# A change to a kernel

A Trainium2 kernel in Tile. Each change is traced through the code before it is run; then its result is given, and at the end why.

## The inputs

The reference program's inputs, by name, type and shape:

~~~text
x: float32 [1, 384, 192, 192]
L0_conv_w_qkv: float32 [1152, 384]
L0_conv_b_qkv: float32 [1152]
L0_conv_w_dw: float32 [1152, 1, 3, 3]
L0_conv_b_dw: float32 [1152]
L0_conv_w_proj: float32 [384, 384]
L0_conv_b_proj: float32 [384]
L0_conv_temperature: float32 [8, 1, 1]
L0_conv_a1: float32 [1]
L0_conv_a2: float32 [1]
L0_conv_a3: float32 [1]
L0_conv_a4: float32 [1]
L1_conv_w0: float32 [384, 1, 13, 13]
L1_conv_w1: float32 [384, 1, 5, 5]
L1_conv_w2: float32 [384, 1, 7, 7]
L1_conv_w3: float32 [384, 1, 5, 5]
L1_conv_w4: float32 [384, 1, 3, 3]
L1_conv_w5: float32 [384, 1, 3, 3]
L1_conv_w6: float32 [384, 1, 3, 3]
L1_conv_bn0: float32 [4, 384]
L1_conv_bn1: float32 [4, 384]
L1_conv_bn2: float32 [4, 384]
L1_conv_bn3: float32 [4, 384]
L1_conv_bn4: float32 [4, 384]
L1_conv_bn5: float32 [4, 384]
L1_conv_bn6: float32 [4, 384]
~~~

## The kernel

This version passes the check below. Parts that the changes do not touch are left out, as marked.

~~~python
from contextlib import ExitStack
import concourse.bass as bass
import concourse.tile as tile
from concourse import mybir
from concourse._compat import with_exitstack
F32 = mybir.dt.float32
AF = mybir.ActivationFunctionType
ALU = mybir.AluOpType
AX = mybir.AxisListType
PSUM = bass.MemoryType.PSUM
DRAM = bass.MemoryType.DRAM
P = 128
C = 384
NJ = C // P
H = W = 192
HW = H * W
HS = WS = 96
NG = 32
HEADS = 8
CH = C // HEADS
NPR = HEADS // 2
KEEP = (CH // 2, CH * 2 // 3, CH * 3 // 4, CH * 4 // 5)
BRANCHES = ((5, 1), (7, 1), (5, 2), (3, 3), (3, 4), (3, 5))
K0 = 13
PAD = K0 // 2
NS = 112
UQ = 4
MR = H // UQ
BR, BC = 8, 16
NT, NBQ = H // BR, W // BC
# ... lines 31 to 34 left out
ME = MR // NE
TE = NT // NE
WP = W + 16
ZS = 24 * BC
AV_BLOCKS = [
# ... lines 40 to 50 left out
def tile_attn_then_large_kernel_conv(ctx: ExitStack, tc: tile.TileContext, a: dict, out: bass.AP):
    nc = tc.nc
    x = a["x"]
    const = ctx.enter_context(tc.tile_pool(name="const", bufs=1))
    dram = ctx.enter_context(tc.tile_pool(name="dram", bufs=1, space=DRAM))
    sums = dram.tile([C, HS * WS], F32, name="sums")
    pds = [dram.tile([2, P, HS // 2 * WS], F32, name=f"pd{j}") for j in range(NJ)]
    zds = [dram.tile([P, UQ * 32, ZS], F32, name=f"zd{j}") for j in range(NJ)]
    KX = BC - 1 + K0 + 32 - K0
    wfd = dram.tile([C, KX * K0], F32, name="wfd")
    ident = const.tile([P, P], F32, name="ident")
# ... lines 62 to 67 left out
    def rsqrt(pool, v, eps, name, least=None):
        shape = list(v.shape)
        ve = pool.tile(shape, F32, name=f"{name}_ve")
        if least is None:
            nc.vector.tensor_scalar(ve, v, eps, None, ALU.add)
        else:
            nc.vector.tensor_scalar(ve, v, least, None, ALU.max)
        sd = pool.tile(shape, F32, name=f"{name}_sd")
        nc.scalar.activation(sd, ve, AF.Sqrt)
        r = pool.tile(shape, F32, name=f"{name}_r")
        nc.vector.reciprocal(r, sd)
        t = pool.tile(shape, F32, name=f"{name}_t")
        nc.vector.tensor_mul(t, r, r)
        nc.vector.tensor_mul(t, t, ve)
        nc.vector.tensor_scalar(t, t, -0.5, 1.5, ALU.mult, ALU.add)
        nc.vector.tensor_mul(r, r, t)
        return r
    def group_stats(pool, psum, mv, name):
        ps = psum.tile([NG, 1], F32, tag="gs", name=f"{name}_ps")
# ... lines 87 to 92 left out
        pb = psum.tile([P, NJ, 1], F32, tag="gs", name=f"{name}_pb")
# ... lines 94 to 101 left out
        pv = psum.tile([NG, 1], F32, tag="gs", name=f"{name}_pv")
# ... lines 103 to 107 left out
        sb = pool.tile([NG, 2], F32, name=f"{name}_sb")
# ... lines 109 to 112 left out
        pc = psum.tile([P, NJ, 2], F32, tag="gs", name=f"{name}_pc")
# ... lines 114 to 122 left out
    gn0 = const.tile([P, NJ, 2], F32, name="gn0")
    mv0 = const.tile([P, NJ, 2], F32, name="mv0")
    with (
        tc.tile_pool(name="s1", bufs=1) as s1,
        tc.tile_pool(name="sx", bufs=4) as sx,
        tc.tile_pool(name="s_ps", bufs=2, space=PSUM) as s_ps,
    ):
        stats = s1.tile([P, NJ, HW // 512, 6], F32, name="stats")
        FB = 4608
        for j in range(NJ):
            for b in range(HW // FB):
                xt = sx.tile([P, FB], F32, name=f"xs_{j}_{b}", tag="xs")
# ... lines 135 to 142 left out
        scale = rsqrt(s1, bn[:, :, 3, :], 1e-5, "bn")
        nc.vector.tensor_mul(scale, scale, bn[:, :, 0, :])
        sh = s1.tile([P, NJ, 7], F32, name="sh")
        nc.vector.tensor_mul(sh, bn[:, :, 2, :], scale)
        nc.vector.tensor_sub(sh, bn[:, :, 1, :], sh)
        nc.vector.tensor_reduce(shift, sh, AX.X, ALU.add)
        wf = s1.tile([P, NJ, KX, K0], F32, name="wf")
        nc.gpsimd.memset(wf, 0.0)
        wbs = []
        for i, (k, _) in enumerate(((K0, 1),) + BRANCHES):
# ... lines 153 to 156 left out
            wbs.append(wb)
        c0 = BC - 1
        for j in range(NJ):
            nc.vector.tensor_scalar(wf[:, j, c0 : c0 + K0, :], wbs[0][:, j], scale[:, j, 0:1], None, ALU.mult)
            for i, (k, r) in enumerate(BRANCHES):
                o = PAD - r * (k - 1) // 2
                n = r * (k - 1) + 1
                zv = wf[:, j, c0 + o : c0 + o + n : r, o : o + n : r]
                nc.vector.scalar_tensor_tensor(zv, wbs[i + 1][:, j], scale[:, j, i + 1 : i + 2], zv, ALU.mult, ALU.add)
        nc.gpsimd.dma_start(
            out=wfd.rearrange("(j p) s -> p j s", p=P), in_=wf.rearrange("p j x y -> p j (x y)")
        )
        for j in range(NJ):
            nc.vector.bn_aggr(mv0[:, j, :], stats[:, j].rearrange("p n s -> p (n s)"))
        nc.vector.tensor_copy(gn0, in_one(group_stats(s1, s_ps, mv0, "g0")))
    mv1 = const.tile([P, NJ, 2], F32, name="mv1")
    pre = const.tile([P, NJ, 2], F32, name="pre")
    bpj = const.tile([P, NJ], F32, name="bpj")
    quarter = const.tile([P, NJ], F32, name="quarter")
    ctx_z, ctx_bd, ctx_l1 = ExitStack(), ExitStack(), ExitStack()
    with ExitStack() as ctx_v:
        vpool = ctx_v.enter_context(tc.tile_pool(name="vpool", bufs=1))
        NM = 3 * NJ
# ... lines 180 to 515 stand in the diff
            tc.tile_pool(name="b1_ps", bufs=2, space=PSUM) as b1_ps,
        ):
            nc.sync.dma_start(out=bpj, in_=a["b_proj"])
            stats = b1.tile([P, NJ, NBB, 6], F32, name="stats_s")
            def load_sums(b):
                sm = bx.tile([P, NJ, NBK], F32, tag="sm", name=f"sm_{b}")
                nc.sync.dma_start(
                    out=sm, in_=sums[:, b * NBK : (b + 1) * NBK].rearrange("(j p) n -> p j n", p=P)
                )
                return sm
            with tc.manual_schedule():
                sms = [load_sums(b) for b in range(2)]
                for b in range(NBB):
                    if b + 2 < NBB:
                        sms.append(load_sums(b + 2))
                    pss = []
                    for i in range(NJ):
                        ps = b1_ps.tile([P, NBK], F32, tag=f"av{i}", name="av")
                        js = AV_BLOCKS[i]
                        for j in js:
                            nc.tensor.matmul(
                                ps,
                                lhsT=bd[:, j, i * P : (i + 1) * P],
                                rhs=v[:, j, b * RB : (b + 1) * RB, :].rearrange("p r w -> p (r w)"),
                                start=(j == js[0]),
                                stop=(j == js[-1]),
                            )
                        pss.append(ps)
# ... lines 544 to 547 left out
                    sm = sms.pop(0)
# ... lines 549 to 554 left out
            nc.vector.reciprocal(t, gn0[:, :, 0])
            nc.vector.tensor_scalar(quarter, t, 0.25, None, ALU.mult)
            nc.vector.tensor_mul(t, t, gn0[:, :, 1])
            nc.vector.tensor_sub(pre[:, :, 0], bpj, t)
            nc.vector.tensor_mul(t, mvs[:, :, 1], quarter)
            nc.vector.tensor_mul(t, t, quarter)
# ... lines 561 to 567 stand in the diff
        l1a = ctx_l1.enter_context(tc.tile_pool(name="l1a", bufs=1, side="right"))
        d1 = ctx_l1.enter_context(tc.tile_pool(name="d1", bufs=1, side="right"))
        d_ps = ctx_l1.enter_context(tc.tile_pool(name="d_ps", bufs=1, space=PSUM))
        l_ps = ctx_l1.enter_context(tc.tile_pool(name="l_ps", bufs=4, space=PSUM))
        par = l1.tile([P, KK, NJ, 2], F32, name="par")
        edge = l1.tile([P, 2, KK, NJ, 2], F32, name="edge")
        cb = l1.tile([P, C], F32, name="cb")
        xn, xp = [], []
        def patches(pool, i):
            t = pool.tile([P, ME + 1, WP], F32, name=f"xn{i}")
            nc.gpsimd.memset(t, 0.0)
            xn.append(t)
            t = pool.tile([P, CC, NQ, NBQ], F32, name=f"xp{i}")
            nc.gpsimd.memset(t, 0.0)
            xp.append(t)
        patches(l1, 0)
        mask = l1.tile([P, UQ, BC], F32, name="mask")
        nc.vector.tensor_copy(mask, ident.rearrange("p (u c) -> p u c", u=UQ)[:, :, PAD : PAD + BC])
        sdb = l1.tile([P, C], F32, name="sdb")
        inside = d1.tile([P, 2], F32, name="inside")
        nc.vector.tensor_reduce(inside[:, 0:1], ident.rearrange("p (a e) -> p e a", e=NE)[:, 1:NE], AX.XY, ALU.add)
# ... lines 589 to 591 left out
        idv = ident.rearrange("p (k c) -> p k c", c=CC)
        def derive(i, stats):
# ... lines 594 to 596 left out
            yield
            yield
# ... lines 599 to 607 left out
            js = range(max(0, i - 1), i + 1)
            for j in js:
# ... lines 610 to 614 left out
                ps = d_ps.tile([P, 2, P], F32, tag="gs", name=f"shp{j}")
# ... lines 616 to 632 left out
                        pp = d_ps.tile([P, KK, NJ * 2], F32, tag="gs", name="pp")
# ... lines 634 to 647 left out
        raws, ups, taps = {}, {}, {}
# ... lines 649 to 652 left out
        def load_rows(k):
# ... lines 654 to 659 left out
            j, kk = divmod(k, KK)
            pd = pds[j]
            for u in range(UQ):
                o = x.offset + k * CC * HW + (u - 2) * W
                rows = ME * UQ * W
# ... lines 665 to 686 left out
        def load_taps(k):
            wt = taps[k] = rotate("wt", k, [P, CC, ZS], 3)
            j, kk = divmod(k, KK)
# ... lines 690 to 701 left out
        def normalize1(k, i):
            j, kk = divmod(k, KK)
            raw, t = raws[k], xn[k % 2]
            m0, m1, pr = ((1, ME, par), (0, 1, edge[:, 0]), (ME, ME + 1, edge[:, 1]))[i]
            nc.scalar.activation(
# ... lines 707 to 709 left out
                bias=pr[:, kk, j, 1:2],
                scale=pr[:, kk, j, 0:1],
            )
        def arrange(k, n=ME):
            t, d = xn[k % 2], xp[k % 2]
            for s0, n in [(ME, 1)] + [(g, n) for g in range(0, ME, n)]:
                row = t[:, s0, :]
                at = d[:, :, 1 + s0, :]
# ... lines 718 to 726 left out
        def convolve(k, c, co):
            wt, d = taps[k], xp[k % 2]
            ps = l_ps.tile([P, NT, NBQ], F32, tag="conv", name="conv")
            for g in range(NGR):
                o = (NGR - 1 - g) * UQ * BC
                nc.tensor.matmul(
                    ps,
# ... lines 734 to 739 left out
            nc.scalar.activation(co[:, c], ps, AF.Identity, bias=cb[:, cc : cc + 1])
        def finish(k, co, lo):
            o = lo.tile([P, TE, 2, W], F32, tag="o", name=f"o_{k}")
            at, of = o[:, 0], co[:, :, 0, :]
            nc.vector.transpose(
                bass.AP(at.tensor, at.offset, [list(at.ap[0]), [2 * W, TE], [BC, NBQ], [W, 2], [1, BC]]),
                bass.AP(
                    of.tensor,
                    of.offset,
                    [list(of.ap[0]), [NBQ, TE], [1, NBQ], [NT * NBQ, CC], [TE * NBQ, NE]],
                ),
            )
            for u in range(UQ):
                nc.gpsimd.dma_start(
                    out=bass.AP(
                        out.tensor,
                        out.offset + k * CC * HW + 2 * u * W,
                        [[ME * UQ * W, CC * NE], [BR * W, TE], [1, 2 * W]],
                    ),
                    in_=o[u * 32 : (u + 1) * 32].rearrange("p t y w -> p t (y w)"),
                )
        running = []
        def advance():
            for g in list(running):
# ... lines 764 to 775 stand in the diff
                def load_sum(n):
                    i, b = divmod(n, NBB)
                    smj[n] = by.tile([P, NBK], F32, tag="smj", name=f"smj_{n}", bufs=5)
                    nc.sync.dma_start(out=smj[n], in_=sums[i * P : (i + 1) * P, b * NBK : (b + 1) * NBK])
                for n in range(4):
                    load_sum(n)
                for n in range(NJ * NBB):
                    i, b = divmod(n, NBB)
                    if n + 4 < NJ * NBB:
                        load_sum(n + 4)
                    if b == 0 and i > 0:
                        running.append(derive(i - 1, stats1))
                    advance()
                    ps = b2_ps.tile([P, NBK], F32, tag="pj", name="pj")
                    for j in range(NJ):
                        nc.tensor.matmul(
                            ps,
                            lhsT=wp[:, j, i * P : (i + 1) * P],
# ... lines 794 to 797 left out
                    pj = by.tile([P, 2, RB // 2, WS], F32, tag="pjs", name="pjs")
                    nc.scalar.activation(
                        pj.rearrange("p y r w -> p r y w"),
                        ps.rearrange("p (r y w) -> p r y w", y=2, w=WS),
                        AF.Identity,
                        bias=bpj[:, i : i + 1],
# ... lines 804 to 832 left out
    with (
        tc.tile_pool(name="l2", bufs=1) as l2,
        tc.tile_pool(name="more", bufs=1) as more,
        tc.tile_pool(name="lo", bufs=2) as lo,
    ):
        pools["more"] = more
        with tc.manual_schedule():
# ... lines 840 to 846 left out
            last = None
            for k in range(NK):
# ... lines 849 to 867 left out
                last = co
# ... lines 869 to 897 left out
    rows = np.zeros((NG, 2, NS), f)
# ... lines 899 to 911 left out
~~~

## The check

Each version is built for the chip and then run in the instruction-level simulator with its race detector on. The run must end, and the outputs must be finite and agree with the reference within bounds. A version can fail by a data race, a semaphore race, a deadlock, NaN or inf, wrong values, a read of memory that it has not written, or a refusal by the build. The simulator fills memory that was never written with NaN and refuses most reads of bytes that still belong to an earlier tile. Tile gives a tile its slot at its first write; tiles of one tag take their slots in the order in which the code first writes them, while other ready work may be reordered; a deadlock over slots is found when the kernel is built.

## Change 1, to the kernel above

~~~diff
--- before.py
+++ after.py
@@ -180,336 +180,399 @@
         R = 4
         NB = HS // R
         SR = 2
+        P2 = 2 * CH
+        NEG = -(2.0**127)
         v = vpool.tile([P, NJ, HS, WS], F32, name="v")
         ssq = vpool.tile([P, 2 * NJ, NB], F32, name="ssq")
-        with tc.tile_pool(name="gram", bufs=1, space=PSUM) as gps:
-            gram = gps.tile([2 * CH, NPR, 2 * CH], F32, name="gram")
-            with (
-                tc.tile_pool(name="a2", bufs=1) as a2,
-                tc.tile_pool(name="ax", bufs=4) as ax,
-                tc.tile_pool(name="aw", bufs=1) as aw,
-                tc.tile_pool(name="qkvps", bufs=2, space=PSUM) as qkvps,
-                tc.tile_pool(name="trps", bufs=2, space=PSUM) as trps,
-                tc.tile_pool(name="jps", bufs=1, space=PSUM) as jps,
-            ):
-                wq = a2.tile([P, NJ, 3 * C], F32, name="wq")
-                nc.sync.dma_start(out=wq, in_=a["wqkvT"].rearrange("(j p) o -> p j o", p=P))
-                bq = a2.tile([P, NM], F32, name="bq")
-                nc.scalar.dma_start(out=bq, in_=a["b_qkv"])
-                wd = a2.tile([P, NM, 9], F32, name="wd")
-                nc.scalar.dma_start(out=wd, in_=a["w_dw"].rearrange("(m p) t -> p m t", p=P))
-                bdw = a2.tile([P, NM], F32, name="bdw")
-                nc.scalar.dma_start(out=bdw, in_=a["b_dw"])
-                gap = a2.tile([P, 7 * BC], F32, name="gap")
-                nc.gpsimd.memset(gap, 0.0)
-                def clear(n):
-                    j, n = divmod(n, 2 * UQ)
-                    u, below = divmod(n, 2)
-                    o, k = ((4 + u + K0) * BC, 7 - u) if below else (0, 4 + u)
-                    zd = zds[j]
-                    nc.gpsimd.dma_start(
-                        out=bass.AP(
-                            zd.tensor, zd.offset + u * 32 * ZS + o, [[UQ * 32 * ZS, P], [ZS, 32], [1, k * BC]]
-                        ),
-                        in_=gap[:, : k * BC].unsqueeze(1).to_broadcast([P, 32, k * BC]),
+        ctx_a, ctx_qk = ExitStack(), ExitStack()
+        gps = ctx_a.enter_context(tc.tile_pool(name="gram", bufs=1, space=PSUM))
+        gram = gps.tile([2 * CH, NPR, 2 * CH], F32, name="gram")
+        a2 = ctx_a.enter_context(tc.tile_pool(name="a2", bufs=1))
+        ax = ctx_a.enter_context(tc.tile_pool(name="ax", bufs=4))
+        aw = ctx_a.enter_context(tc.tile_pool(name="aw", bufs=1))
+        qkvps = ctx_a.enter_context(tc.tile_pool(name="qkvps", bufs=2, space=PSUM))
+        a1 = ctx_qk.enter_context(tc.tile_pool(name="a1", bufs=1))
+        trps = ctx_qk.enter_context(tc.tile_pool(name="trps", bufs=2, space=PSUM))
+        jps = ctx_qk.enter_context(tc.tile_pool(name="jps", bufs=1, space=PSUM))
+        zp = ctx_z.enter_context(tc.tile_pool(name="zp", bufs=1, side="right"))
+        wqk = a1.tile([P, NJ, 2 * C], F32, name="wqk")
+        wv = a2.tile([P, NJ, C], F32, name="wv")
+        wqkv = a["wqkvT"].rearrange("(j p) o -> p j o", p=P)
+        nc.sync.dma_start(out=wqk, in_=wqkv[:, :, : 2 * C])
+        nc.sync.dma_start(out=wv, in_=wqkv[:, :, 2 * C :])
+        bq = a2.tile([P, NM], F32, name="bq")
+        nc.scalar.dma_start(out=bq, in_=a["b_qkv"])
+        wd = a2.tile([P, NM, 9], F32, name="wd")
+        nc.scalar.dma_start(out=wd, in_=a["w_dw"].rearrange("(m p) t -> p m t", p=P))
+        bdw = a2.tile([P, NM], F32, name="bdw")
+        nc.scalar.dma_start(out=bdw, in_=a["b_dw"])
+        gap = a2.tile([P, 7 * BC], F32, name="gap")
+        nc.gpsimd.memset(gap, 0.0)
+        def clear(n):
+            j, n = divmod(n, 2 * UQ)
+            u, below = divmod(n, 2)
+            o, k = ((4 + u + K0) * BC, 7 - u) if below else (0, 4 + u)
+            zd = zds[j]
+            nc.gpsimd.dma_start(
+                out=bass.AP(
+                    zd.tensor, zd.offset + u * 32 * ZS + o, [[UQ * 32 * ZS, P], [ZS, 32], [1, k * BC]]
+                ),
+                in_=gap[:, : k * BC].unsqueeze(1).to_broadcast([P, 32, k * BC]),
+            )
+        pool_t = []
+        for m in range(NM):
+            pt = (a1 if m < 2 * NJ else a2).tile([P, R + 2, WS + 2], F32, name=f"pooled{m}")
+            nc.gpsimd.memset(pt, 0.0)
+            pool_t.append(pt)
+        def rows(b):
+            k0 = 1 if b == 0 else 0
+            return k0, R - k0, R - k0 + (1 if b == NB - 1 else 0)
+        xts, accs = {}, {}
+        def load(B, sb):
+            row0 = (B % NB * R + sb * SR) * 2
+            xt = ax.tile([P, NJ, 2 * SR * W], F32, tag="xt", name=f"xt_{B}_{sb}")
+            nc.sync.dma_start(
+                out=xt,
+                in_=x[:, row0 * W : (row0 + 2 * SR) * W].rearrange("(j p) n -> p j n", p=P),
+            )
+            xts[B, sb] = xt
+        def normalize(B, sb, j):
+            xt = xts[B, sb]
+            nc.scalar.activation(xt[:, j], xt[:, j], AF.Identity, bias=gn0[:, j, 1:2], scale=gn0[:, j, 0:1])
+        def add_up(B, sb, j):
+            if (sb * NJ + j < 4) != (B < NB):
+                return
+            xv = xts[B, sb][:, j].rearrange("p (r y w x) -> p r y w x", r=SR, y=2, x=2)
+            t = aw.tile([P, SR, WS], F32, tag="sum", name="sum", bufs=2)
+            nc.gpsimd.tensor_add(t, xv[:, :, 0, :, 0], xv[:, :, 0, :, 1])
+            nc.gpsimd.tensor_add(t, t, xv[:, :, 1, :, 0])
+            nc.gpsimd.tensor_add(t, t, xv[:, :, 1, :, 1])
+            o = (B % NB * R + sb * SR) * WS
+            nc.gpsimd.dma_start(
+                out=sums[j * P : (j + 1) * P, o : o + SR * WS], in_=t.rearrange("p r w -> p (r w)")
+            )
+        def project(B, m, sb):
+            ps = qkvps.tile([P, SR, 512], F32, tag="qkv", name="qkv")
+            xt = xts[B, sb]
+            wq, mm = (wqk, m) if m < 2 * NJ else (wv, m - 2 * NJ)
+            for r in range(SR):
+                for j in range(NJ):
+                    nc.tensor.matmul(
+                        ps[:, r, : 2 * W],
+                        lhsT=wq[:, j, mm * P : (mm + 1) * P],
+                        rhs=xt[:, j, r * 2 * W : (r + 1) * 2 * W],
+                        start=(j == 0),
+                        stop=(j == NJ - 1),
                     )
-                pool_t = []
-                for m in range(NM):
-                    pt = a2.tile([P, R + 2, WS + 2], F32, name=f"pooled{m}")
-                    nc.gpsimd.memset(pt, 0.0)
-                    pool_t.append(pt)
-                def rows(b):
-                    k0 = 1 if b == 0 else 0
-                    return k0, R - k0, R - k0 + (1 if b == NB - 1 else 0)
-                xts, accs = {}, {}
-                def load(b, sb):
-                    row0 = (b * R + sb * SR) * 2
-                    xt = ax.tile([P, NJ, 2 * SR * W], F32, tag="xt", name=f"xt_{b}_{sb}")
-                    nc.sync.dma_start(
-                        out=xt,
-                        in_=x[:, row0 * W : (row0 + 2 * SR) * W].rearrange("(j p) n -> p j n", p=P),
+            return ps
+        def pool(m, sb, ps):
+            mx = aw.tile([P, SR, WS], F32, tag="mx", name="mx", bufs=2)
+            nc.vector.tensor_reduce(
+                mx,
+                ps[:, :, : 2 * W].rearrange("p r (y w x) -> p r w y x", y=2, x=2),
+                AX.XY,
+                ALU.max,
+            )
+            k = 2 + sb * SR
+            nc.scalar.activation(
+                pool_t[m][:, k : k + SR, 1 : 1 + WS], mx, AF.Identity, bias=bq[:, m : m + 1]
+            )
+        def begin(b, m):
+            k0, n, na = rows(b)
+            if m >= 2 * NJ:
+                o = b * R - 1 + k0
+                acc = v[:, m - 2 * NJ, o : o + na, :]
+            else:
+                acc = a1.tile([P, R + 1, WS], F32, name=f"acc_{b}_{m}", tag="acc", bufs=7)
+            accs[b, m] = acc
+            nc.scalar.activation(
+                acc[:, :na],
+                pool_t[m][:, k0 + 1 : k0 + 1 + na, 1 : 1 + WS],
+                AF.Identity,
+                bias=bdw[:, m : m + 1],
+                scale=wd[:, m, 4:5],
+            )
+        def taps(b, m, half):
+            k0, n, na = rows(b)
+            acc = accs[b, m]
+            for t in ((0, 1, 2, 3), (5, 6, 7, 8))[half]:
+                dy, dx = divmod(t, 3)
+                nt = na if dy < 2 else n
+                nc.vector.scalar_tensor_tensor(
+                    acc[:, :nt],
+                    pool_t[m][:, k0 + dy : k0 + dy + nt, dx : dx + WS],
+                    wd[:, m, t : t + 1],
+                    acc[:, :nt],
+                    ALU.mult,
+                    ALU.add,
+                )
+        def end(b, m):
+            if m < 2 * NJ:
+                na = rows(b)[2]
+                junk = jps.tile([P, R + 1, WS], F32, name=f"junk_{b}_{m}", tag="junk")
+                nc.scalar.activation(
+                    junk[:, :na], accs[b, m][:, :na], AF.Square, accum_out=ssq[:, m, b : b + 1]
+                )
+            if b < NB - 1:
+                pt = pool_t[m]
+                nc.scalar.copy(pt[:, 0:2, 1 : 1 + WS], pt[:, R : R + 2, 1 : 1 + WS])
+        def turn(b, i):
+            n = min(P, rows(b)[2] * WS - i * P)
+            qk = []
+            for s in range(2):
+                ps = trps.tile([P, C], F32, tag="tr", name="tr")
+                for j in range(NJ):
+                    acc = accs[b, s * NJ + j].rearrange("p r w -> p (r w)")
+                    nc.tensor.transpose(ps[:n, j * P : (j + 1) * P], acc[:, i * P : i * P + n], ident)
+                t = a1.tile([P, C], F32, tag=f"qk{s}", name=f"qk{s}")
+                nc.scalar.copy(t[:n], ps[:n])
+                qk.append(t)
+            return qk, n, (b, i) == (0, 0), (b, i) == (NB - 1, chunks(NB - 1) - 1)
+        def chunks(b):
+            return -(-rows(b)[2] * WS // P)
+        def add_gram(qk, n, first, last):
+            for pr in range(NPR):
+                cols = slice(pr * 2 * CH, (pr + 1) * 2 * CH)
+                nc.tensor.matmul(
+                    gram[:, pr, :],
+                    lhsT=qk[0][:n, cols],
+                    rhs=qk[1][:n, cols],
+                    start=(first and pr == 0),
+                    stop=(last and pr == NPR - 1),
+                    skip_group_check=True,
+                )
+        def strip(n):
+            j, q = divmod(n, NB // NJ)
+            ZQ = 32 * NJ // NB
+            c0 = q * ZQ
+            if q == 0:
+                wfj[0] = zp.tile([P, KX, K0], F32, name=f"wf{j}", tag="wf")
+                nc.sync.dma_start(
+                    out=wfj[0].rearrange("p x y -> p (x y)"), in_=wfd[j * P : (j + 1) * P, :]
+                )
+            src, zd = wfj[0], zds[j]
+            z = zp.tile([P, ZQ, K0 * BC], F32, name=f"z_{n}", tag="z")
+            nc.gpsimd.tensor_copy(
+                z.rearrange("p a (r x) -> p a r x", x=BC),
+                bass.AP(
+                    src.tensor,
+                    src.offset + (BC - 1 + c0) * K0 + K0 - 1,
+                    [list(src.ap[0]), [K0, ZQ], [-1, K0], [-K0, BC]],
+                ),
+            )
+            for u in range(UQ):
+                nc.gpsimd.dma_start(
+                    out=bass.AP(
+                        zd.tensor,
+                        zd.offset + (u * 32 + c0) * ZS + (4 + u) * BC,
+                        [[UQ * 32 * ZS, P], [ZS, ZQ], [1, K0 * BC]],
+                    ),
+                    in_=z,
+                )
+        wfj = [None]
+        def attend(c1, c_ps):
+            half = c1.tile([P2, 2], F32, name="half")
+            nc.sync.dma_start(out=half, in_=a["half"])
+            shid = c1.tile([P, 3 * P], F32, name="shid")
+            nc.sync.dma_start(out=shid, in_=a["shid"])
+            temp = c1.tile([P2, NPR], F32, name="temp")
+            tm = a["temperature"]
+            for s in range(2):
+                nc.sync.dma_start(
+                    out=temp[s * CH : (s + 1) * CH, :],
+                    in_=bass.AP(tm.tensor, tm.offset + s * NPR, [[0, CH], [1, NPR]]),
+                )
+            gain = c1.tile([P2, len(KEEP)], F32, name="gain")
+            nc.sync.dma_start(
+                out=gain, in_=bass.AP(a["gain"].tensor, a["gain"].offset, [[0, P2], [1, len(KEEP)]])
+            )
+            wide = c1.tile([P2, NPR, C], F32, name="wide")
+            nc.gpsimd.memset(wide, 0.0)
+            some = [c1.tile([P2, NPR, 8], F32, name=f"some{n}") for n in range(2)]
+            for t in some:
+                nc.gpsimd.memset(t, NEG)
+            yield
+            ss = c1.tile([P, 2 * NJ], F32, name="ss")
+            nc.vector.tensor_reduce(ss, ssq, AX.X, ALU.add)
+            nc.vector.tensor_scalar(ss, ss, 1e-24, None, ALU.max)
+            yield
+            rn = c1.tile([P, 2 * NJ], F32, name="rn")
+            nc.scalar.activation(rn, ss, AF.Sqrt)
+            yield
+            nc.vector.reciprocal(rn, rn)
+            t = c1.tile([P, 2 * NJ], F32, name="rnt")
+            nc.vector.tensor_mul(t, rn, rn)
+            nc.vector.tensor_mul(t, t, ss)
+            yield
+            nc.vector.tensor_scalar(t, t, -0.5, 1.5, ALU.mult, ALU.add)
+            nc.vector.tensor_mul(rn, rn, t)
+            yield
+            rb = c1.tile([P, NJ, P2], F32, name="rb")
+            nc.vector.tensor_copy(rb, rn[:, NJ:].unsqueeze(2).to_broadcast([P, NJ, P2]))
+            yield
+            yield
+            rkp = c_ps.tile([P2, C], F32, name="rkp", tag="att")
+            for j in range(NJ):
+                nc.tensor.matmul(rkp[:, j * P : (j + 1) * P], lhsT=rb[:, j], rhs=ident, start=True, stop=True)
+            rqp = c_ps.tile([P2, NPR], F32, name="rqp", tag="att")
+            for pr in range(NPR):
+                js = [j for j in range(NJ) if abs(P2 * pr - P * j) < P]
+                for j in js:
+                    o = P + P2 * pr - P * j
+                    nc.tensor.matmul(
+                        rqp[:, pr : pr + 1],
+                        lhsT=shid[:, o : o + P2],
+                        rhs=rn[:, j : j + 1],
+                        start=(j == js[0]),
+                        stop=(j == js[-1]),
                     )
-                    xts[b, sb] = xt
-                def normalize(b, sb, j):
-                    xt = xts[b, sb]
-                    nc.scalar.activation(xt[:, j], xt[:, j], AF.Identity, bias=gn0[:, j, 1:2], scale=gn0[:, j, 0:1])
-                def add_up(b, sb, j):
-                    xv = xts[b, sb][:, j].rearrange("p (r y w x) -> p r y w x", r=SR, y=2, x=2)
-                    t = aw.tile([P, SR, WS], F32, tag="sum", name="sum", bufs=2)
-                    nc.gpsimd.tensor_add(t, xv[:, :, 0, :, 0], xv[:, :, 0, :, 1])
-                    nc.gpsimd.tensor_add(t, t, xv[:, :, 1, :, 0])
-                    nc.gpsimd.tensor_add(t, t, xv[:, :, 1, :, 1])
-                    o = (b * R + sb * SR) * WS
-                    nc.gpsimd.dma_start(
-                        out=sums[j * P : (j + 1) * P, o : o + SR * WS], in_=t.rearrange("p r w -> p (r w)")
+            rk = c1.tile([P2, NPR, P2], F32, name="rk")
+            nc.scalar.copy(rk.rearrange("p a b -> p (a b)"), rkp)
+            yield
+            rqt = c1.tile([P2, NPR], F32, name="rqt")
+            nc.vector.tensor_copy(rqt, rqp)
+            gs = c1.tile([P2, NPR, P2], F32, name="gs")
+            nc.vector.tensor_mul(gs, gram, rk)
+            yield
+            s = c1.tile([P2, NPR, CH], F32, name="s")
+            nc.vector.tensor_scalar(s, gs[:, :, 0:CH], half[:, 0:1], None, ALU.mult)
+            nc.vector.scalar_tensor_tensor(s, gs[:, :, CH:P2], half[:, 1:2], s, ALU.mult, ALU.add)
+            yield
+            bc = [P2, NPR, CH]
+            nc.vector.tensor_mul(s, s, rqt.unsqueeze(2).to_broadcast(bc))
+            nc.vector.tensor_mul(s, s, temp.unsqueeze(2).to_broadcast(bc))
+            yield
+            mx = c1.tile([P2, NPR], F32, name="mxs")
+            nc.vector.tensor_reduce(mx, s, AX.X, ALU.max)
+            e = c1.tile([P2, NPR, CH], F32, name="e")
+            nc.vector.tensor_sub(e, s, mx.unsqueeze(2).to_broadcast(bc))
+            nc.scalar.activation(e, e, AF.Exp)
+            yield
+            at = c1.tile([P2, NPR, CH], F32, name="at")
+            def soft(i, left):
+                me = c1.tile([P2, NPR, CH], F32, name=f"me{i}")
+                nc.vector.scalar_tensor_tensor(me, left, NEG, e, ALU.is_equal, ALU.mult)
+                zs = c1.tile([P2, NPR], F32, name=f"zs{i}")
+                nc.vector.tensor_reduce(zs, me, AX.X, ALU.add)
+                nc.vector.reciprocal(zs, zs)
+                yield
+                nc.vector.tensor_scalar(zs, zs, gain[:, i : i + 1], None, ALU.mult)
+                zb = zs.unsqueeze(2).to_broadcast(bc)
+                if i == 0:
+                    nc.vector.tensor_mul(at, me, zb)
+                else:
+                    nc.vector.tensor_mul(me, me, zb)
+                    nc.vector.tensor_add(at, at, me)
+                yield
+            left, taken = s, 0
+            top = c1.tile([P2, NPR, 8], F32, name="top")
+            for i, kk in enumerate(KEEP):
+                while taken < kk:
+                    n = min(8, kk - taken)
+                    rest = c1.tile([P2, NPR, CH], F32, name=f"left{i}_{taken}")
+                    for pr in range(NPR):
+                        nc.vector.max(top[:, pr], left[:, pr])
+                        which = top
+                        if n < 8:
+                            which = some[i % 2]
+                            nc.vector.tensor_copy(which[:, pr, :n], top[:, pr, :n])
+                        nc.vector.match_replace(rest[:, pr], which[:, pr], left[:, pr], NEG)
+                        yield
+                    left, taken = rest, taken + n
+                yield from soft(i, left)
+            for pr in range(NPR):
+                for h in range(2):
+                    o = pr * P2 + h * CH
+                    nc.vector.tensor_scalar(wide[:, pr, o : o + CH], at[:, pr, :], half[:, h : h + 1], None, ALU.mult)
+                yield
+            yield
+            for j in range(NJ):
+                bp = c_ps.tile([P, C], F32, name=f"bdp{j}", tag="att")
+                for pr in range(NPR):
+                    nc.tensor.matmul(
+                        bp[:, pr * P2 : (pr + 1) * P2],
+                        lhsT=wide[:, pr, j * P : (j + 1) * P],
+                        rhs=ident[:P2, :P2],
+                        start=True,
+                        stop=True,
                     )
-                def project(b, m, sb):
-                    ps = qkvps.tile([P, SR, 512], F32, tag="qkv", name="qkv")
-                    xt = xts[b, sb]
-                    for r in range(SR):
-                        for j in range(NJ):
-                            nc.tensor.matmul(
-                                ps[:, r, : 2 * W],
-                                lhsT=wq[:, j, m * P : (m + 1) * P],
-                                rhs=xt[:, j, r * 2 * W : (r + 1) * 2 * W],
-                                start=(j == 0),
-                                stop=(j == NJ - 1),
-                            )
-                    return ps
-                def pool(b, m, sb, ps):
-                    mx = aw.tile([P, SR, WS], F32, tag="mx", name="mx", bufs=2)
-                    nc.vector.tensor_reduce(
-                        mx,
-                        ps[:, :, : 2 * W].rearrange("p r (y w x) -> p r w y x", y=2, x=2),
-                        AX.XY,
-                        ALU.max,
-                    )
-                    k = 2 + sb * SR
-                    nc.scalar.activation(
-                        pool_t[m][:, k : k + SR, 1 : 1 + WS], mx, AF.Identity, bias=bq[:, m : m + 1]
-                    )
-                def begin(b, m):
-                    k0, n, na = rows(b)
-                    if m >= 2 * NJ:
-                        o = b * R - 1 + k0
-                        acc = v[:, m - 2 * NJ, o : o + na, :]
-                    else:
-                        acc = aw.tile([P, R + 1, WS], F32, name=f"acc_{b}_{m}", tag="acc", bufs=7)
-                    accs[b, m] = acc
-                    nc.scalar.activation(
-                        acc[:, :na],
-                        pool_t[m][:, k0 + 1 : k0 + 1 + na, 1 : 1 + WS],
-                        AF.Identity,
-                        bias=bdw[:, m : m + 1],
-                        scale=wd[:, m, 4:5],
-                    )
-                def taps(b, m, half):
-                    k0, n, na = rows(b)
-                    acc = accs[b, m]
-                    for t in ((0, 1, 2, 3), (5, 6, 7, 8))[half]:
-                        dy, dx = divmod(t, 3)
-                        nt = na if dy < 2 else n
-                        nc.vector.scalar_tensor_tensor(
-                            acc[:, :nt],
-                            pool_t[m][:, k0 + dy : k0 + dy + nt, dx : dx + WS],
-                            wd[:, m, t : t + 1],
-                            acc[:, :nt],
-                            ALU.mult,
-                            ALU.add,
-                        )
-                def end(b, m):
-                    if m < 2 * NJ:
-                        na = rows(b)[2]
-                        junk = jps.tile([P, R + 1, WS], F32, name=f"junk_{b}_{m}", tag="junk")
-                        nc.scalar.activation(
-                            junk[:, :na], accs[b, m][:, :na], AF.Square, accum_out=ssq[:, m, b : b + 1]
-                        )
-                    if b < NB - 1:
-                        pt = pool_t[m]
-                        nc.scalar.copy(pt[:, 0:2, 1 : 1 + WS], pt[:, R : R + 2, 1 : 1 + WS])
-                def turn(b, i):
-                    n = min(P, rows(b)[2] * WS - i * P)
-                    qk = []
-                    for s in range(2):
-                        ps = trps.tile([P, C], F32, tag="tr", name="tr")
-                        for j in range(NJ):
-                            acc = accs[b, s * NJ + j].rearrange("p r w -> p (r w)")
-                            nc.tensor.transpose(ps[:n, j * P : (j + 1) * P], acc[:, i * P : i * P + n], ident)
-                        t = aw.tile([P, C], F32, tag=f"qk{s}", name=f"qk{s}")
-                        nc.scalar.copy(t[:n], ps[:n])
-                        qk.append(t)
-                    return qk, n, (b, i) == (0, 0), (b, i) == (NB - 1, chunks(NB - 1) - 1)
-                def chunks(b):
-                    return -(-rows(b)[2] * WS // P)
-                def add_gram(qk, n, first, last):
-                    for pr in range(NPR):
-                        cols = slice(pr * 2 * CH, (pr + 1) * 2 * CH)
-                        nc.tensor.matmul(
-                            gram[:, pr, :],
-                            lhsT=qk[0][:n, cols],
-                            rhs=qk[1][:n, cols],
-                            start=(first and pr == 0),
-                            stop=(last and pr == NPR - 1),
-                            skip_group_check=True,
-                        )
-                NU = 2 * NM
-                late = {}
-                def at(step, f, *args):
-                    late.setdefault(step, []).append((f, args))
-                turned = []
-                def turn_next(b, i):
-                    turned.append(turn(b, i))
-                def gram_next():
-                    add_gram(*turned.pop(0))
-                with tc.manual_schedule():
-                    for b in range(2):
-                        for sb in range(2):
-                            load(b, sb)
-                    for sb in range(2):
-                        for j in range(NJ):
-                            normalize(0, sb, j)
-                            add_up(0, sb, j)
-                    for s in range(NB * NU):
-                        b, u = divmod(s, NU)
-                        m, sb = divmod(u, 2)
-                        if u == 0 and 1 <= b < NB - 1:
-                            for i in range(2):
-                                load(b + 1, i)
-                        for f, args in late.pop(s, ()):
-                            f(*args)
-                        pool(b, m, sb, project(b, m, sb))
-                        if u == 4 and b < NJ * 2 * UQ:
-                            clear(b)
-                        if 9 <= u < 15 and b + 1 < NB:
-                            normalize(b + 1, *divmod(u - 9, NJ))
-                            at(s + 1, add_up, b + 1, *divmod(u - 9, NJ))
-                        if sb == 1:
-                            at(s + 1, begin, b, m)
-                            for half in range(2):
-                                at(s + 2 + half, taps, b, m, half)
-                            at(s + 4, end, b, m)
-                            if m == 2 * NJ - 1:
-                                for i in range(chunks(b)):
-                                    at(s + 4 + 2 * i, turn_next, b, i)
-                                    at(s + 5 + 2 * i, gram_next)
-                    for s in sorted(late):
-                        for f, args in late[s]:
-                            f(*args)
-            zp = ctx_z.enter_context(tc.tile_pool(name="zp", bufs=1, side="right"))
-            wf = zp.tile([P, NJ, KX, K0], F32, name="wf")
-            nc.sync.dma_start(
-                out=wf.rearrange("p j x y -> p j (x y)"), in_=wfd.rearrange("(j p) s -> p j s", p=P)
-            )
-            ZQ = 8
-            for j in range(NJ):
-                for c0 in range(0, 32, ZQ):
-                    src, zd = wf[:, j], zds[j]
-                    z = zp.tile([P, ZQ, K0 * BC], F32, name=f"z_{j}_{c0}", tag="z", bufs=3)
-                    nc.gpsimd.tensor_copy(
-                        z.rearrange("p a (r x) -> p a r x", x=BC),
-                        bass.AP(
-                            src.tensor,
-                            src.offset + (BC - 1 + c0) * K0 + K0 - 1,
-                            [list(src.ap[0]), [K0, ZQ], [-1, K0], [-K0, BC]],
-                        ),
-                    )
-                    for u in range(UQ):
-                        nc.gpsimd.dma_start(
-                            out=bass.AP(
-                                zd.tensor,
-                                zd.offset + (u * 32 + c0) * ZS + (4 + u) * BC,
-                                [[UQ * 32 * ZS, P], [ZS, ZQ], [1, K0 * BC]],
-                            ),
-                            in_=z,
-                        )
-            P2 = 2 * CH
-            bdp = ctx_bd.enter_context(tc.tile_pool(name="bdp", bufs=1))
-            bd = bdp.tile([P, NJ, C], F32, name="bd")
-            with (
-                tc.tile_pool(name="c1", bufs=1) as c1,
-                tc.tile_pool(name="c2", bufs=2) as c2,
-                tc.tile_pool(name="c_ps", bufs=1, space=PSUM) as c_ps,
-            ):
-                half = c1.tile([P2, 2], F32, name="half")
-                nc.sync.dma_start(out=half, in_=a["half"])
-                shid = c1.tile([P, 3 * P], F32, name="shid")
-                nc.sync.dma_start(out=shid, in_=a["shid"])
-                lower = c1.tile([P2, CH, CH], F32, name="lower")
-                nc.sync.dma_start(
-                    out=lower.rearrange("p a b -> p (a b)"),
-                    in_=bass.AP(a["lower"].tensor, a["lower"].offset, [[0, P2], [1, CH * CH]]),
-                )
-                temp = c1.tile([P2, NPR], F32, name="temp")
-                tm = a["temperature"]
-                for s in range(2):
-                    nc.scalar.dma_start(
-                        out=temp[s * CH : (s + 1) * CH, :],
-                        in_=bass.AP(tm.tensor, tm.offset + s * NPR, [[0, CH], [1, NPR]]),
-                    )
-                gain = c1.tile([P2, len(KEEP)], F32, name="gain")
-                nc.scalar.dma_start(
-                    out=gain, in_=bass.AP(a["gain"].tensor, a["gain"].offset, [[0, P2], [1, len(KEEP)]])
-                )
-                ss = c1.tile([P, 2 * NJ], F32, name="ss")
-                nc.vector.tensor_reduce(ss, ssq, AX.X, ALU.add)
-                rn = rsqrt(c1, ss, 0.0, "rn", least=1e-24)
-                rkp = c_ps.tile([P2, C], F32, name="rkp")
+                yield
+                nc.scalar.copy(bd[:, j, :], bp)
+                yield
+        late = {}
+        def at(step, f, *args):
+            late.setdefault(step, []).append((f, args))
+        turned = []
+        def turn_next(b, i):
+            turned.append(turn(b, i))
+        def gram_next():
+            add_gram(*turned.pop(0))
+        attention = []
+        def begin_attention():
+            nonlocal bd
+            ctx_qk.close()
+            ctx_z.close()
+            bd = ctx_bd.enter_context(tc.tile_pool(name="bdp", bufs=1, side="right")).tile([P, NJ, C], F32, name="bd")
+            c1 = ctx_qk.enter_context(tc.tile_pool(name="c1", bufs=1))
+            c_ps = ctx_qk.enter_context(tc.tile_pool(name="c_ps", bufs=2, space=PSUM))
+            attention.append(attend(c1, c_ps))
+        bd = None
+        steps = [
+            (B, u, (2 * NJ if B >= NB else 0) + u // 2, u % 2)
+            for B in range(2 * NB)
+            for u in range(2 * NJ if B >= NB else 4 * NJ)
+        ]
+        with tc.manual_schedule():
+            for B in range(2):
+                for sb in range(2):
+                    load(B, sb)
+            for sb in range(2):
                 for j in range(NJ):
-                    rb = c2.tile([P, P2], F32, tag="rb", name=f"rb{j}")
-                    nc.vector.tensor_copy(rb, rn[:, NJ + j : NJ + j + 1].to_broadcast([P, P2]))
-                    nc.tensor.matmul(rkp[:, j * P : (j + 1) * P], lhsT=rb, rhs=ident, start=True, stop=True)
-                rqt = c1.tile([P2, NPR], F32, name="rqt")
-                for pr in range(NPR):
-                    rqp = c_ps.tile([P2, 1], F32, name=f"rqp{pr}", tag="rqp", bufs=2)
-                    js = [j for j in range(NJ) if abs(P2 * pr - P * j) < P]
-                    for j in js:
-                        o = P + P2 * pr - P * j
-                        nc.tensor.matmul(
-                            rqp, lhsT=shid[:, o : o + P2], rhs=rn[:, j : j + 1], start=(j == js[0]), stop=(j == js[-1])
-                        )
-                    nc.vector.tensor_copy(rqt[:, pr : pr + 1], rqp)
-                rk = c1.tile([P2, NPR, P2], F32, name="rk")
-                nc.vector.tensor_copy(rk.rearrange("p a b -> p (a b)"), rkp)
-                gs = c1.tile([P2, NPR, P2], F32, name="gs")
-                nc.vector.tensor_mul(gs, gram, rk)
-                s = c1.tile([P2, NPR, CH], F32, name="s")
-                nc.vector.tensor_scalar(s, gs[:, :, 0:CH], half[:, 0:1], None, ALU.mult)
-                nc.vector.scalar_tensor_tensor(s, gs[:, :, CH:P2], half[:, 1:2], s, ALU.mult, ALU.add)
-                bc = [P2, NPR, CH]
-                nc.vector.tensor_mul(s, s, rqt.unsqueeze(2).to_broadcast(bc))
-                nc.vector.tensor_mul(s, s, temp.unsqueeze(2).to_broadcast(bc))
-                rank = c1.tile([P2, NPR, CH], F32, name="rank")
-                for pr in range(NPR):
-                    si = s[:, pr, :].unsqueeze(1).to_broadcast([P2, CH, CH])
-                    sj = s[:, pr, :].unsqueeze(2).to_broadcast([P2, CH, CH])
-                    t0 = c2.tile([P2, CH, CH], F32, tag="t0", name=f"t0_{pr}")
-                    t1 = c2.tile([P2, CH, CH], F32, tag="t1", name=f"t1_{pr}")
-                    nc.vector.tensor_tensor(t0, si, sj, ALU.is_equal)
-                    nc.vector.tensor_mul(t0, t0, lower)
-                    nc.vector.tensor_tensor(t1, si, sj, ALU.is_gt)
-                    nc.vector.tensor_add(t0, t0, t1)
-                    nc.vector.tensor_reduce(rank[:, pr, :], t0, AX.X, ALU.add)
-                mx = c1.tile([P2, NPR], F32, name="mxs")
-                nc.vector.tensor_reduce(mx, s, AX.X, ALU.max)
-                e = c1.tile([P2, NPR, CH], F32, name="e")
-                nc.vector.tensor_sub(e, s, mx.unsqueeze(2).to_broadcast(bc))
-                nc.scalar.activation(e, e, AF.Exp)
-                at = c1.tile([P2, NPR, CH], F32, name="at")
-                for i, kk in enumerate(KEEP):
-                    me = c2.tile([P2, NPR, CH], F32, tag="me", name=f"me{i}")
-                    nc.vector.scalar_tensor_tensor(me, rank, float(kk), e, ALU.is_lt, ALU.mult)
-                    zs = c2.tile([P2, NPR], F32, tag="zs", name=f"zs{i}")
-                    nc.vector.tensor_reduce(zs, me, AX.X, ALU.add)
-                    nc.vector.reciprocal(zs, zs)
-                    nc.vector.tensor_scalar(zs, zs, gain[:, i : i + 1], None, ALU.mult)
-                    zb = zs.unsqueeze(2).to_broadcast(bc)
-                    if i == 0:
-                        nc.vector.tensor_mul(at, me, zb)
-                    else:
-                        nc.vector.tensor_mul(me, me, zb)
-                        nc.vector.tensor_add(at, at, me)
-                wide = c1.tile([P2, NPR, C], F32, name="wide")
-                nc.gpsimd.memset(wide, 0.0)
-                for pr in range(NPR):
+                    normalize(0, sb, j)
+                    add_up(0, sb, j)
+            for s, (B, u, m, sb) in enumerate(steps):
+                b = B % NB
+                if u == 0 and 1 <= B < 2 * NB - 1:
+                    for i in range(2):
+                        load(B + 1, i)
+                for f, args in late.pop(s, ()):
+                    f(*args)
+                if attention:
+                    next(attention[0], None)
+                pool(m, sb, project(B, m, sb))
+                if B < NB and u == 4:
+                    clear(b)
+                if B < NB and u == 6:
+                    strip(b)
+                if B + 1 < 2 * NB:
+                    ahead = (u - 6,) if B < NB else (2 * u - 6, 2 * u - 5)
+                    for n in ahead:
+                        if 0 <= n < 2 * NJ:
+                            normalize(B + 1, *divmod(n, NJ))
+                            at(s + 1, add_up, B + 1, *divmod(n, NJ))
+                if sb == 1:
+                    at(s + 1, begin, b, m)
                     for h in range(2):
-                        o = pr * P2 + h * CH
-                        nc.vector.tensor_scalar(
-                            wide[:, pr, o : o + CH], at[:, pr, :], half[:, h : h + 1], None, ALU.mult
-                        )
-                for j in range(NJ):
-                    bp = c_ps.tile([P, C], F32, name=f"bdp{j}", tag="bdp", bufs=2)
-                    for pr in range(NPR):
-                        nc.tensor.matmul(
-                            bp[:, pr * P2 : (pr + 1) * P2],
-                            lhsT=wide[:, pr, j * P : (j + 1) * P],
-                            rhs=ident[:P2, :P2],
-                            start=True,
-                            stop=True,
-                        )
-                    nc.vector.tensor_copy(bd[:, j, :], bp)
+                        at(s + 2 + h, taps, b, m, h)
+                    at(s + 4, end, b, m)
+                    if m == 2 * NJ - 1:
+                        for i in range(chunks(b)):
+                            at(s + 4 + 2 * i, turn_next, b, i)
+                            at(s + 5 + 2 * i, gram_next)
+                        if b == NB - 1:
+                            at(s + 5 + 2 * i, begin_attention)
+            for s in sorted(late):
+                for f, args in late[s]:
+                    f(*args)
+            assert next(attention[0], attention) is attention
+        ctx_qk.close()
+        ctx_a.close()
         RB = 4
         NBK = RB * WS
         NBB = HS // RB
+        b2 = ctx_v.enter_context(tc.tile_pool(name="b2", bufs=1))
+        wp = b2.tile([P, NJ, C], F32, name="wp")
+        nc.sync.dma_start(out=wp, in_=a["wprojT"].rearrange("(j p) o -> p j o", p=P))
         with (
             tc.tile_pool(name="b1", bufs=1) as b1,
             tc.tile_pool(name="bx", bufs=3) as bx,
@@ -561,7 +624,6 @@
             nc.vector.tensor_sub(pre[:, :, 1], mv0[:, :, 1], t)
             nc.vector.memset(mv1, 1.0)
         ctx_bd.close()
-        ctx_z.close()
         NK = C // CC
         KK = P // CC
         l1 = ctx_l1.enter_context(tc.tile_pool(name="l1", bufs=1, side="right"))
@@ -764,12 +826,9 @@
                 if next(g, running) is running:
                     running.remove(g)
         with (
-            tc.tile_pool(name="b2", bufs=1) as b2,
             tc.tile_pool(name="by", bufs=3) as by,
             tc.tile_pool(name="b2_ps", bufs=3, space=PSUM) as b2_ps,
         ):
-            wp = b2.tile([P, NJ, C], F32, name="wp")
-            nc.sync.dma_start(out=wp, in_=a["wprojT"].rearrange("(j p) o -> p j o", p=P))
             stats1 = l1.tile([P, NJ, NBB, 6], F32, name="stats_t")
             with tc.manual_schedule():
                 smj = {}
~~~

### Trace

1. Hunks in order.
 - Hunk 1, pools: `ctx_a` holds gram, a2, ax, aw, qkvps. `ctx_qk` holds a1, trps, jps, later c1 and c_ps. zp stays on the right side and opens early.
 - Weights: `wq` becomes `wqk` and `wv`. Pooled tiles 0..5 go to a1, 6..8 to a2.
 - `acc` moves to a1, tag "acc", still `bufs=7`. `turn` takes its SBUF tiles from a1.
 - `add_up` is split over two passes. `strip` replaces the block that built zds.
 - `attend` is a generator; ranks are replaced by `max` and `match_replace`.
 - The loop runs 2*NB blocks: 12 steps each for q and k, then 6 each for v.
 - b2 and `wp` move ahead of b1. Hunk 2 drops the late `ctx_z.close()`. Hunk 3 drops the late b2 and `wp`.

2. PSUM banks: gram is 4*96*4 = 1536 B, 1 bank. qkv is 2 slots of 4096 B, 4 banks. tr is 2, junk is 1. The total is 8. After `ctx_qk.close()` the two "att" slots take freed banks, each at most 1536 B. This closes.

3. SBUF in bytes. v 110592, ssq 576, wv 4608, bq+wd+bdw 396, gap 448, pooled 9*2352 = 21168, xt 4*9216 = 36864, sum and mx 3072, wqk 9216, acc 7*1920 = 13440, qk0 and qk1 3072. In zp, KX = 47, so wf is 47*13*4 = 2444 and z is 4*208*4 = 3328. The sum is 209224. ident adds 512 and the printed small const tiles 120, giving 209856. The Trainium skill's SBUF page gives about 208 KiB usable. That leaves about 3,000 B for padding and for const tiles that are left out. No overflow is shown by the printed lines.

4. Step arithmetic. For B < NB, u runs 0..11 and m = u//2 is 0..5. For B >= NB, u runs 0..5 and m = 6..8. A v tile's sb=1 step s has its end at s+4, and the next `pool` of the same m is at s+5. The carried rows are therefore copied before they are overwritten. This closes.

5. Do the `acc` slots still suffice when a block shrinks from 18 steps to 12? `begin` is called by `at(s + 1, begin, b, m)` and takes `tag="acc", bufs=7`. For block 0 the begins are at steps 2, 4, 6, 8, 10, 12: six tiles.
 Block 0's m=5, sb=1 is s=11. `rows(0)` gives na=3, 288 columns, 3 chunks. `at(s + 4 + 2 * i, turn_next, b, i)` puts turns at 15, 17, 19.
 Every `turn` reads `accs[b, s * NJ + j]` for all six tiles, so none of the six can be released before step 19's transposes.
 Block 1 starts at step 12. Its m=0, sb=1 is s=13, begin at 14: seventh tile, last slot. Its m=1 is s=15, begin at 16: eighth tile. That one needs the slot of `acc_0_0`, whose last reader is `turn(0, 2)` at step 19, later in the code.

6. Was this so before? With NU=18 the turns of block 0 were also at 15, 17, 19, but block 1's first begin was at s=19, step 20, after all turns. Six slots were enough there, so the constant 7 fitted the old spacing. Now begins at 14, 16 and 18 all precede turn 19, so nine are live.

7. Can the wait of `begin(1, 1)` be met? `begin` writes with `nc.scalar.activation`, on ACT. It waits for the PE transposes of `turn(0, 2)` and for the release of `acc_0_0`.
 Those transposes write `trps.tile([P, C], F32, tag="tr")`, with two slots, and each turn uses both. `turn(0, 2)` needs the slots of `turn(0, 1)` to be released.
 They are released by `nc.scalar.copy(t[:n], ps[:n])` of step 17, on ACT too, and the code places it after step 16's `begin(1, 1)`.
 The loop is under `tc.manual_schedule()`, read here as keeping each engine's order as written. The Trainium skill's PSUM page states that the ScalarE queue is strict FIFO. The cycle is: ACT begin(1,1) → PE turn(0,2) → ACT copy of turn(0,1) → behind ACT begin(1,1).

8. A second route to the same stop: step 16's `pool` has an ACT activation freeing one of two `mx` slots, behind `begin(1, 1)`. The reduce at 16 can take an `mx` slot; on VectorE `taps(1, 1, 0)`, queued for step 17, needs the tile of `begin(1, 1)` and stands ahead of the reduce at 17. PE might still reach turn(0,2) in code order, but the "tr" cycle of step 7 stops it regardless. Could the scheduler reorder around it? Outside a manual schedule, the ready copy of turn(0,1) could pass the blocked begin. The manual block is what removes that freedom, and its implementation is not printed.

9. Middle trip, B=5: turns of block 4 are at u=3, 5, 7 of block 5, and begins of block 5 at u=2, 4, 6. The same overlap recurs in every q/k block.

10. `load` in both passes: four xt slots, with B+1 loaded at u=0 of B. In the v pass, normalizes are at u=3,4,5 with n=0..5, and the last add_ups are at u=0 of the next block, using that block's live xt. First-pass add_up keeps indices 0..3 and the second keeps 4, 5, so each sums region is written once. This closes.

11. `attend`: KEEP is 24, 32, 36, 38, so the takes are 8,8,8,8,4,2. The partial takes use `some[0]` with 4 values and `some[1]` with 2, the rest NEG. Matching NEG replaces NEG by NEG. `(left == NEG) * e` selects exactly the taken entries. `at` is local to `attend`, so the scheduler's `at` is untouched. This closes.

12. `begin_attention`: the last q/k step is s=287, chunks are 4, so it is queued at 298 after the last gram. All acc readers precede it in code. There are then 144-11 steps of v work for the generator, which has roughly 60 yields. `bd` is assigned before `attend` uses it. bdp is on the right after zp closed, and is closed before l1. This closes.

13. `strip(n)`: 24 calls, q = 0..7, ZQ=4, c0 = 0..28. The columns cover 32. Its zds range lies between the two cleared ranges. This closes.

14. Weighing: the only fault found is the slot cycle on tag "acc", met in block 1 on every q/k block. It rests on program order per engine, which the manual block appears to impose. The forecast is a deadlock over slots, found when the kernel is built. The reservation is the unseen behaviour of `manual_schedule`.

Verdict before the run: it deadlocks (chance of passing: 14 in 100).

### Result

The version deadlocked.

~~~text
DeadlockException: Deadlock detected!
Tile xt_3_0_1051 (needed by I-1052, InstDMACopy from kernel.py::234) is waiting for a slot of tag 'xt' of pool 'ax' (bufs=4); all of that tag's slots are held by xt_1_0_525, xt_1_1_527, xt_2_0_768, xt_2_1_770.
Tile acc_1_1_858 (needed by I-859, InstActivation from kernel.py::288) is waiting for a slot of tag 'acc' of pool 'a1' (bufs=7); all of that tag's slots are held by acc_0_0_575, acc_0_1_605, acc_0_2_639, acc_0_3_692, acc_0_4_737, acc_0_5_776, acc_1_0_809.
If the tiles on a line above must be live at the same time, raise bufs= for their tag or give some of them another tag.
  line 967, in kernel: with tile.TileContext(nc) as tc:
~~~

## Trying a fix

Steps 5 to 7 found it: `acc_1_1` is the eighth tile, and the seven holders include block 0's six. The `xt_3_0` line follows from it. A repair must put `turn(0, 2)` before `begin(1, 1)`; nine slots would need 3840 B against step 3's about 3,000.

~~~diff
--- before.py
+++ after.py
@@ -558,6 +558,6 @@
                     if m == 2 * NJ - 1:
                         for i in range(chunks(b)):
-                            at(s + 4 + 2 * i, turn_next, b, i)
-                            at(s + 5 + 2 * i, gram_next)
+                            at(s + 4 + i // 2, turn_next, b, i)
+                            at(s + 4 + i // 2, gram_next)
                         if b == NB - 1:
                             at(s + 5 + 2 * i, begin_attention)
~~~

Block 0's turns run at 15, 15 and 16. The last is queued at step 11, so it precedes `begin(1, 1)`, queued at 15 for 16; seven slots suffice in each block. Each gram directly follows its turn, so the single `qk` slots free in order. The last block's four chunks end at 292, before `begin_attention` at 298. No memory is added. The risk is a second fault in `attend`, never yet reached. Chance of passing: 80 in 100.

The patched version passed the check.

The run confirms that seven slots suffice once the turns move up; the patched version was not run on a chip. The patch cures the fault. It gives up the steps between each turn and its gram. In the cause, "A repair must" is too strong: an eighth slot, with turns at 15, 16 and 17, would by count of slots also do, if its 1920 B fit beside the const tiles left out. "nine slots would need 3840 B" is the cost of the two added slots alone.

## Why change 1 failed

The message gives one part of the rule: tiles of one tag that must be live at the same time need that many `bufs`, or some of them need another tag. With fewer slots a first write waits, and the wait can end only if the last use of the slot's old tile does not itself depend on work that must come after that write. The passing kernel was protected by `NU = 2 * NM`, which put block 1's first begin at step 20, behind all of block 0's turns.

On a chip. The build stops while the instructions are being ordered, so no program exists and nothing reaches a chip.

The trace in hindsight. The decisive work is steps 5 to 7: nine tiles live against seven slots, and a begin on ScalarE ahead of the copy that it depends on. Two false statements stand elsewhere. Step 8, "PE might still reach turn(0,2) in code order": the `add_gram` of step 18 comes first and reads `qk` tiles filled by the blocked copy. Step 12, "144-11 steps of v work": `next(attention[0], None)` runs from step 298 to 431, which is 134 calls, ample for the 55 yields. Step 7 took the effect of `tc.manual_schedule()` as a guess. The results of the failing and the patched version fit that reading, though neither prints an order. The 209856 bytes of step 3 recount correctly; const tiles left out remain unseen, but the patched version, which adds no memory, was built.

To carry over. When a software-pipelined loop under a manual schedule gets a shorter block while its delayed readers keep their step offsets, recount the tiles live between the next block's first writes and the last delayed read, and compare with `bufs`. Where the count is larger, check whether the delayed read needs work that is queued behind the write that waits.
